# A change to a kernel

A Trainium2 kernel in raw Bass. Each change is traced through the code before it is run; then its result is given, and at the end why.

## The inputs

From the reference program:

~~~python
kernel_name = 'mk_metaformer_d2_conv_nhwc128_5f3189'
~~~

The reference program's inputs, by name, type and shape:

~~~text
x: float32 [64, 56, 56, 128]
L0_conv_qkv_weight: float32 [384, 128]
L0_conv_qkv_bias: float32 [384]
L0_conv_proj_weight: float32 [128, 128]
L0_conv_proj_bias: float32 [128]
L0_conv_rel_bias_table: float32 [169, 4]
L0_ffn_W: float32 [128, 128]
L0_ffn_V: float32 [128, 128]
L0_ffn_gamma: float32 [128]
L0_ffn_beta: float32 [128]
L1_conv_Wf: float32 [128, 128]
L1_conv_bf: float32 [128]
L1_conv_Wi: float32 [128, 128]
L1_conv_bi: float32 [128]
L1_conv_Wd: float32 [128, 128]
L1_conv_bd: float32 [128]
L1_conv_A_real: float32 [64, 7, 7]
L1_conv_A_imag: float32 [64, 7, 7]
L1_conv_B_real: float32 [64, 7, 7]
L1_conv_B_imag: float32 [64, 7, 7]
L1_ffn_gate_w: float32 [64, 128]
L1_ffn_gate_b: float32 [64]
L1_ffn_weight1: float32 [64, 129, 512]
L1_ffn_weight2: float32 [64, 513, 128]
~~~

## The kernel

This version passes the check below. Parts that the changes do not touch are left out, as marked.

~~~python
from contextlib import ExitStack
import numpy as np
import concourse.bass as bass
from concourse import mybir
ALU = mybir.AluOpType
ACT = mybir.ActivationFunctionType
AX = mybir.AxisListType
F32 = mybir.dt.float32
BF16 = mybir.dt.bfloat16
P = 128
C = 128
H = W = 56
S = H * W
T = 2 * W
NT = S // T
GT = 4
NG = NT // GT
WIN = 7
L = WIN * WIN
SHIFT = 3
NW = W // WIN
NH = 4
HD = C // NH
E = 64
HID = 512
OS = 8
TOPK = 8
class Image:
    def __init__(self, idx, half, par):
        self.idx, self.half, self.par = idx, half, par
    def step(self, n):
        idx, par = self.idx + n, (self.par + n) % 2
        half = self.half + (n - par + self.par) // 2
        return Image(idx, half, par)
def wait(eng, sem, value):
    if isinstance(value, int) and value <= 0:
        return
    eng.wait_ge(sem, value)
# ... lines 39 to 51 stand in the diff
                    x1_d, xh_d, gram):
    sems = []
    with ExitStack() as ctx:
        def sb(name, shape, dt=F32):
            return ctx.enter_context(nc.sbuf_tensor(name, shape, dt))
        def ps(name, shape):
            return ctx.enter_context(nc.psum_tensor(name, shape, F32))
        def sem(name):
            s = nc.alloc_semaphore(name)
            sems.append(s)
            return s
        XL = [sb(f"XL{i}", [T, NT, C]) for i in range(2)]
        XR = [sb(f"XR{i}", [T, NT, C]) for i in range(2)]
        XH = [sb(f"XH{i}", [T, NT, C + 1]) for i in range(2)]
        XT = [sb(f"XT{i}", [C, NW, NW, L]) for i in range(2)]
        OTs = [sb(f"OTs{i}", [C, H, W]) for i in range(2)]
        QT = [sb(f"QT{i}", [C, NW * L + 16]) for i in range(2)]
        KB = [sb(f"KB{i}", [C, NW, NH, L]) for i in range(2)]
        Vb = [sb(f"Vb{i}", [P, NW, 2, 66]) for i in range(2)]
        SS = [sb(f"SS{i}", [P, 16, L]) for i in range(2)]
        PP = [sb(f"PP{i}", [P, 4, NH, 64]) for i in range(2)]
        PT = [sb(f"PT{i}", [P, 4, 2, P]) for i in range(2)]
        On = [sb(f"On{i}", [P, 4, C]) for i in range(2)]
        BT = [sb(f"BT{i}", [P, 4, NH, L]) for i in range(2)]
        mx = [sb(f"mx{i}", [P, 16]) for i in range(2)]
        rc = sb("rc", [P, 2, 4, 2])
        wq = sb("wq", [C, 3 * C])
        wp = sb("wp", [C, C])
        ident = sb("ident", [P, P])
        shift = sb("shift", [T, 2, W])
        ones = sb("ones", [P, P])
        qkb = sb("qkb", [C, 3])
        qsb = sb("qsb", [C, 1])
        bvb = sb("bvb", [C, P])
        pbr = sb("pbr", [1, C])
        pbias = sb("pbias", [P, C])
        mk = sb("mk", [P, 4, L])
        rel = sb("rel", [P, NH, L])
        nhalf = sb("nhalf", [T, GT])
        epst = sb("epst", [T, 2, GT])
        st = sb("st", [T, GT, 6])
        mean = [sb(f"mean{i}", [T, GT]) for i in range(2)]
        var = [sb(f"var{i}", [T, GT]) for i in range(2)]
        tmp = sb("tmp", [T, 2, GT])
        rst = [sb(f"rst{i}", [T, GT]) for i in range(2)]
        st2 = sb("st2", [T, GT, 6])
# ... lines 98 to 103 stand in the diff
        pT = ps("pT", [P, 2, 512])
        pX = ps("pX", [P, 512])
        pG = pO[:, 0, 264:264 + C + 1]
        cst = sem("cst"); cst2 = sem("cst2"); ini = sem("ini"); relA = sem("relA")
        relB = sem("relB"); tab = sem("tab"); ctab = sem("ctab"); bvd = sem("bvd"); pbd = sem("pbd")
        pbd2 = sem("pbd2"); zer = sem("zer"); zer2 = sem("zer2"); qsd = sem("qsd"); sh_d = sem("sh_d")
        xl_ld = [sem(f"xl_ld{i}") for i in range(2)]
        xr_ld = [sem(f"xr_ld{i}") for i in range(2)]
        x1_st = [sem(f"x1_st{i}") for i in range(2)]
        xh_st = [sem(f"xh_st{i}") for i in range(2)]
        st_d = sem("st_d"); mo_d = sem("mo_d"); mo2_d = sem("mo2_d"); ag_d = sem("ag_d"); ep_d = sem("ep_d"); rs_d = sem("rs_d"); xn_d = sem("xn_d")
        xt_ps = sem("xt_ps"); xt_sb = sem("xt_sb")
        q_ps = sem("q_ps"); k_ps = sem("k_ps"); q_sb = sem("q_sb"); k_sb = sem("k_sb")
        s_ps = sem("s_ps"); s_add = sem("s_add"); s_mx = sem("s_mx"); s_sub = sem("s_sub"); p_sb = sem("p_sb")
        pt_ps = sem("pt_ps"); pt_sb = sem("pt_sb")
        v_ps = sem("v_ps"); v_sb = sem("v_sb")
# ... lines 120 to 126 stand in the diff
        PROJ = {0: [0, 1], 1: [2], 2: [3], 3: [4], 4: [5], 5: [6]}
        MOM = {s + 1: g for s, g in PROJ.items()}
        GRAM = {s + 2: g for s, g in PROJ.items()}
        UNITS = len(PROJ)
        def bodies(body, eng):
            body(Image(-1, -1, 1), False, False, True)
            body(Image(0, 0, 0), False, True, True)
            body(Image(1, 0, 1), True, True, True)
            if B > 4:
                body(Image(2, 1, 0), True, True, True)
                body(Image(3, 1, 1), True, True, True)
            if B > 6:
                with eng.Fori(0, (B - 6) // 2) as i:
                    body(Image(i * 2 + 4, i + 2, 0), True, True, True)
                    body(Image(i * 2 + 5, i + 2, 1), True, True, True)
            body(Image(B - 2, B // 2 - 1, 0), True, True, True)
            body(Image(B - 1, B // 2 - 1, 1), True, True, False)
            body(Image(B, B // 2, 0), True, False, False)
        block = ctx.enter_context(nc.Block())
        @block.sync
        def _(sp):
            sp.dma_start(wq[:], w_qkvT).then_inc(cst, 16)
            sp.dma_start(wp[:], w_projT).then_inc(cst, 16)
            sp.dma_start(ident[:], ident_d).then_inc(cst, 16)
            sp.dma_start(ones[:], ones_d).then_inc(cst, 16)
            sp.dma_start(qkb[:], qkv_bias.rearrange("(t c) -> c t", t=3), allow_slow_non_contiguous=True).then_inc(cst, 16)
            sp.dma_start(pbr[:], proj_bias.rearrange("(a c) -> a c", a=1)).then_inc(cst, 16)
            sp.dma_start(mk[:], mask).then_inc(cst, 16)
            for b in range(2):
                sp.dma_start(XL[b][:], tokens_of(x, b)).then_inc(xl_ld[b], 16)
            def body(m, prev, main, nxt):
                if main and (nxt or not isinstance(m.idx, int)) and not (isinstance(m.idx, int) and m.idx + 2 >= B):
                    wait(sp, xt_ps, m.idx * NG + NG)
                    sp.dma_start(XL[m.par][:], tokens_of(x, m.idx + 2)).then_inc(xl_ld[m.par], 16)
                if main:
                    wait(sp, x1_st[m.par], m.half * (16 * PIECES))
                    sp.dma_start(XR[m.par][:], tokens_of(x, m.idx)).then_inc(xr_ld[m.par], 16)
                if prev:
                    q = m.step(-1)
                    wait(sp, x1_sb, m.idx * NG)
                    sp.dma_start(tokens_of(x1_d, q.idx), XR[q.par][:]).then_inc(x1_st[q.par], 16)
                    wait(sp, xh_sb, m.idx * NG)
                    sp.dma_start(tokens_of(xh_d, q.idx), XH[q.par][:, :, 0:C]).then_inc(xh_st[q.par], 16)
            bodies(body, sp)
            for i in range(2):
                sp.wait_ge(x1_st[i], B // 2 * 16 * PIECES)
                sp.wait_ge(xh_st[i], B // 2 * 16 * PIECES)
        @block.gpsimd
        def _(pool):
            pool.memset(epst[:, 0, :], 1e-6)
            pool.memset(epst[:, 1, :], 1e-5)
            pool.memset(nhalf[:], -0.5).then_inc(zer2, 1)
            pool.wait_ge(zer2, 1)
            pool.wait_ge(zer, 1)
            for qy in range(WIN):
                for qx in range(WIN):
                    o = (WIN - 1 - qy) * (2 * WIN - 1) + WIN - 1 - qx
                    q = qy * WIN + qx
                    src = bass.AP(tensor=rel_table.tensor, offset=rel_table.offset + o,
                                  ap=[[1, 1], [(2 * WIN - 1) ** 2, NH], [2 * WIN - 1, WIN], [1, WIN]])
                    pool.dma_start(rel[q:q + 1, :, :].rearrange("p h (a b) -> p h a b", a=WIN), src).then_inc(relA, 16)
            pool.wait_ge(relA, 16 * L)
            pool.dma_start(rel[64:64 + L, :, :], rel[0:L, :, :]).then_inc(relB, 16)
            def powers(m, ep_sem, a_sem, r_sem, a, r, base):
                wait(pool, a_sem, base)
                pool.tensor_tensor(r, a, epst[:, m, :], ALU.add).then_inc(ep_sem, 1)
                wait(pool, ep_sem, base)
                pool.tensor_tensor(r, r, nhalf[:, 0:GT], ALU.pow).then_inc(r_sem, 1)
            def body(m, prev, main, nxt):
                n = m.step(1)
                g0 = m.idx * NW
                for wi in range(NW):
                    if nxt and wi < NG:
                        wait(pool, xn_d, n.idx * NG + max(wi - 1, 0))
                        powers(0, ep_d, ag_d, rs_d, var[wi % 2][:], rst[wi % 2][:], n.idx * NG + wi + 1)
                    if main:
                        pool.wait_ge(s_mx, g0 + wi + 1)
                        sv = SS[wi % 2]
                        pool.tensor_tensor(sv[:], sv[:], mx[wi % 2][:].unsqueeze(2).broadcast_to([P, 16, L]),
                                           ALU.subtract).then_inc(s_sub, 1)
                        if wi < NG:
                            if wi == 0:
                                pool.wait_ge(xr_ld[m.par], m.half * (16 * PIECES) + 16 * PIECES)
                                if isinstance(m.idx, int) and m.idx == 0:
                                    pool.wait_ge(pbd2, 1)
                            xr = XR[m.par][:, GT * wi:GT * wi + GT, :]
                            pool.tensor_tensor(xr, xr, pbias[0:T, :].unsqueeze(1).broadcast_to([T, GT, C]),
                                               ALU.add).then_inc(xr_b, 1)
                    if prev and wi in PROJ:
                        for k in PROJ[wi]:
# ... lines 217 to 224 stand in the diff
            for i in range(2):
                dve.memset(QT[i][:], 0.0)
                dve.memset(KB[i][:], 0.0)
                dve.memset(PP[i][:], 0.0)
                dve.memset(Vb[i][:], 0.0).then_inc(ini, 1)
            dve.memset(gram[:], 0.0)
            for i in range(2):
                w = dve.memset(XH[i][:, :, C:C + 1], 1.0)
            w.then_inc(g_z, 1)
            dve.memset(rel[:], 0.0).then_inc(zer, 1)
            dve.wait_ge(ini, 2)
            for i in range(2):
                dve.memset(Vb[i][0:64, :, :, 64:65], 1.0)
                dve.memset(Vb[i][64:P, :, :, 65:66], 1.0).then_inc(ini, 1)
            dve.wait_ge(cst, 16 * 7)
            dve.tensor_scalar(qsb[:], qkb[:, 0:1], float(HD) ** -0.5, None, ALU.mult).then_inc(qsd, 1)
            rows = ident[0:T, 0:T].rearrange("p (r w) -> p r w", r=2)
            dve.tensor_copy(shift[:, :, 0:W - SHIFT], rows[:, :, SHIFT:W])
            dve.tensor_copy(shift[:, :, W - SHIFT:W], rows[:, :, 0:SHIFT]).then_inc(sh_d, 1)
            dve.tensor_copy(bvb[:], qkb[:, 2:3].broadcast_to([C, P])).then_inc(bvd, 1)
            dve.wait_ge(pbd, 1)
            dve.tensor_copy(pbias[:], pV[:, 0:C]).then_inc(pbd2, 1)
            dve.wait_ge(relB, 16)
            for last in range(2):
# ... lines 249 to 261 stand in the diff
                for wi in range(NW):
                    g = g0 + wi
                    if nxt and wi < NG:
                        if wi == 0:
                            dve.wait_ge(xl_ld[n.par], n.half * (16 * PIECES) + 16 * PIECES)
                        wait(dve, rs_d, n.idx * NG + max(wi - 1, 0))
                        wait(dve, xn_d, n.idx * NG + max(wi - 1, 0))
                        stats(XL[n.par][:, GT * wi:GT * wi + GT, :], st, mean[wi % 2][:], var[wi % 2][:],
                              tmp[:, 0, :], st_d, mo_d, ag_d, n.idx * NG + wi + 1)
                    if nxt and wi >= 1:
                        k = wi - 1
                        dve.wait_ge(rs_d, n.idx * NG + k + 1)
                        for t in range(GT):
                            xv = XL[n.par][:, GT * k + t, :]
                            i = dve.tensor_scalar(xv, xv, mean[k % 2][:, t:t + 1], rst[k % 2][:, t:t + 1],
                                                  ALU.subtract, ALU.mult)
                        i.then_inc(xn_d, 1)
                    if main:
                        dve.wait_ge(s_ps, g + 1)
                        wait(dve, p_sb, g - 1)
                        if isinstance(m.idx, int) and g == 0:
                            dve.wait_ge(tab, 8)
                        dve.tensor_tensor(SS[wi % 2][:].rearrange("p (a b) l -> p a (b l)", a=2), pS[:, :, 0:8 * L],
                                          BT[wi == NW - 1][:].rearrange("p (a b) h l -> p a (b h l)", a=2),
                                          ALU.add).then_inc(s_add, 1)
                        dve.wait_ge(s_add, g + 1)
                        dve.tensor_reduce(mx[wi % 2][:], SS[wi % 2][:], AX.X, ALU.max).then_inc(s_mx, 1)
                    if prev and wi in GRAM:
                        u = q.idx * UNITS + list(GRAM).index(wi)
                        dve.wait_ge(g_ps, u + 1)
                        wait(dve, g_sb, u)
                        dve.tensor_tensor(gram[:], gram[:], pG, ALU.add).then_inc(g_sb, 1)
                    if main:
                        dve.wait_ge(v_ps, g + 1)
                        wait(dve, o_ps, g - 1)
                        for o in range(2):
                            i = dve.tensor_copy(Vb[wi % 2][64 * o:64 * o + L, :, :, HD * o:HD * o + HD],
                                                pV[64 * o:64 * o + L, :].rearrange("p (w a d) -> p w a d", w=NW, a=2))
                        i.then_inc(v_sb, 1)
                    if main and not (isinstance(m.idx, int) and g == 0) or (prev and wi == 0):
                        dve.wait_ge(o_ps, g)
                        wait(dve, on_sb, g - 1)
                        dve.reciprocal(rc[:], pO[:, :, 0:264].rearrange("p a (w e) -> p a w e", e=66)[:, :, :, 64:66]
                                       ).then_inc(r_sb, 1)
                        dve.wait_ge(r_sb, g)
                        wait(dve, ot_ps, g - 2)
                        for hp in range(2):
                            i = dve.tensor_tensor(
                                On[(wi + 1) % 2][:, :, 64 * hp:64 * hp + 64].rearrange("p w (h d) -> p w h d", h=2),
                                pO[:, hp, 0:264].rearrange("p (w e) -> p w e", e=66)[:, :, 0:64]
                                .rearrange("p w (h d) -> p w h d", h=2),
                                rc[:, hp, :, :].unsqueeze(3).broadcast_to([P, 4, 2, HD]), ALU.mult)
                        i.then_inc(on_sb, 1)
                    if prev and wi in PROJ:
                        for k in PROJ[wi]:
                            b = q.idx * NG + k
                            dve.wait_ge(pj_ps, b + 1)
                            dve.wait_ge(xr_b, q.idx * NG + NG)
                            n0 = GT * ORDER[k]
                            xv = XR[q.par][:, n0:n0 + GT, :]
                            dve.tensor_tensor(xv, pT[0:T, 1, :].rearrange("p (t c) -> p t c", t=GT), xv,
                                              ALU.add).then_inc(x1_sb, 1)
# ... lines 324 to 343 stand in the diff
        @block.scalar
        def _(act):
            act.wait_ge(qsd, 1)
            act.wait_ge(ini, 4)
            def turn(n, k):
                act.wait_ge(xt_ps, n.idx * NG + k + 1)
                wait(act, v_ps, (n.idx - 1) * NW)
                r0, r1 = 2 * GT * k, 2 * GT * (k + 1)
                cuts = [r0] + [r for r in range(r0 + 1, r1) if (r - SHIFT) % WIN == 0] + [r1]
                for h0, h1 in zip(cuts, cuts[1:]):
                    row, i0 = divmod((h0 - SHIFT) % H, WIN)
                    src = pX[:, W * (h0 - r0):W * (h1 - r0)].rearrange("c (r w k) -> c w r k", w=NW, k=WIN)
                    dst = XT[n.par][:, row, :, :].rearrange("c w (r k) -> c w r k", r=WIN)
                    i = act.copy(dst[:, :, i0:i0 + h1 - h0, :], src)
                i.then_inc(xt_sb, 1)
            def evacuate_qk(g, par):
                act.wait_ge(q_ps, g + 1)
                wait(act, s_ps, g - 1)
                act.activation(QT[par][:, 0:NW * L], pX[:, 0:NW * L], ACT.Identity, bias=qsb[:, 0:1],
                               scale=float(HD) ** -0.5).then_inc(q_sb, 1)
                act.wait_ge(k_ps, g + 1)
                for h in range(NH):
                    r = slice(HD * h, HD * h + HD)
                    i = act.activation(KB[par][r, :, h, :], pV[r, 0:NW * L].rearrange("c (w l) -> c w l", l=L),
                                       ACT.Identity, bias=qkb[r, 1:2])
                i.then_inc(k_sb, 1)
            def body(m, prev, main, nxt):
                n, q = m.step(1), m.step(-1)
                g0 = m.idx * NW
                for wi in range(NW):
                    g = g0 + wi
                    if main and wi + 1 < NW:
                        evacuate_qk(g + 1, (wi + 1) % 2)
                    elif wi == NW - 1 and nxt and main:
                        evacuate_qk(g + 1, 0)
                    if main and not (isinstance(m.idx, int) and g == 0) or (prev and wi == 0):
                        wait(act, o_ps, g - 2)
                        for a in range(2):
                            act.wait_ge(pt_ps, g * 2 - 1 + a)
                            act.copy(PT[(wi + 1) % 2][:, 2 * a:2 * a + 2, :, :].rearrange("p a b c -> p (a b c)"),
                                     pT[:, a, :]).then_inc(pt_sb, 1)
                    if nxt and wi >= 1:
                        turn(n, wi - 1)
                    if (main and not (isinstance(m.idx, int) and g < 2)) or (prev and wi < 2):
                        act.wait_ge(ot_ps, g - 1)
                        im, row = (q, NW - 2 + wi) if wi < 2 else (m, wi - 2)
                        wait(act, pj_ps, (im.idx - 1) * NG)
                        turned = pT[:, 0, :].rearrange("c (w e) -> c w e", w=NW)[:, :, 0:L].rearrange("c w (r k) -> c w r k", r=WIN)
                        r0 = WIN * row + SHIFT
                        for h0, a, e in ((r0, 0, min(WIN, H - r0)), (0, H - r0, WIN)):
                            if a < e:
                                dst = OTs[im.par][:, h0:h0 + e - a, :]
                                act.copy(dst[:, :, SHIFT:SHIFT + W - WIN].rearrange("c r (w k) -> c w r k", w=NW - 1),
                                         turned[:, 0:NW - 1, a:e, :])
# ... lines 398 to 403 stand in the diff
                        act.activation(PP[wi % 2][:].rearrange("p w h k -> p (w h) k")[:, :, 0:L], SS[wi % 2][:],
                                       ACT.Exp).then_inc(p_sb, 1)
                if nxt and not main:
                    evacuate_qk(0, 0)
            bodies(body, act)
        @block.tensor
        def _(pe):
            pe.wait_ge(cst, 16 * 7)
            pe.wait_ge(bvd, 1)
            pe.wait_ge(sh_d, 1)
            pe.wait_ge(g_z, 1)
            pe.matmul(pV[:, 0:C], bvb[:], wp[:], start=True, stop=False)
            pe.matmul(pV[:, 0:C], ones[0:1, :], pbr[:], start=False, stop=True).then_inc(pbd, 1)
            pe.wait_ge(pbd2, 1)
            def windows(im, wi):
                return XT[im.par][:, wi, :, :].rearrange("c w l -> c (w l)")
            def qk(im, wi, g, g_main=True):
                if wi != 2:
                    turned = im.idx * NG + (NG - 1 if wi == 0 and g_main else NG + max(wi - 2, 0))
                    pe.wait_ge(xt_sb, min(turned, B * NG) if isinstance(turned, int) else turned)
                wait(pe, q_sb, g)
                out = pX[:, 0:NW * L]
                pe.matmul(out, wq[:, 0:C], windows(im, wi), start=True, stop=True).then_inc(q_ps, 1)
                wait(pe, v_sb, g - 1)
                wait(pe, k_sb, g)
                out = pV[:, 0:NW * L]
                pe.matmul(out, wq[:, C:2 * C], windows(im, wi), start=True, stop=True).then_inc(k_ps, 1)
            def scores(g, par):
                pe.wait_ge(q_sb, g + 1)
                pe.wait_ge(k_sb, g + 1)
                wait(pe, s_add, g)
                for w in range(NW):
                    p, s = w // 2, w % 2
                    i = pe.matmul(pS[64 * s:64 * s + 64, p // 2, (p % 2) * NH * L:(p % 2 + 1) * NH * L],
                                  QT[par][:, w * L:w * L + 64], KB[par][:, w, :, :].rearrange("c h k -> c (h k)"),
                                  start=True, stop=True)
                i.then_inc(s_ps, 1)
            def turn_probs(g, par):
                pe.wait_ge(p_sb, g + 1)
                wait(pe, ot_sb, g - 1)
                for a in range(2):
# ... lines 445 to 458 left out
                                      wq[:, 2 * C:3 * C].rearrange("c (a b d) -> c a b d", a=2, b=2)[:, :, o, :],
                                      start=True, stop=True)
                i.then_inc(v_ps, 1)
            def turn_x(n, k, g):
                pe.wait_ge(xn_d, n.idx * NG + k + 1)
                wait(pe, xt_sb, n.idx * NG + k)
                wait(pe, q_sb, g)
                for t in range(GT):
                    i = pe.transpose(pX[:, T * t:T * t + T], XL[n.par][:, GT * k + t, :], shift[:].rearrange("p r w -> p (r w)"))
                i.then_inc(xt_ps, 1)
            def weigh(g, par):
                pe.wait_ge(pt_sb, g * 2 + 2)
                pe.wait_ge(v_sb, g + 1)
                wait(pe, on_sb, g)
                for hp in range(2):
                    for w in range(NW):
                        p, s = w // 2, w % 2
                        i = pe.matmul(pO[64 * s:64 * s + 64, hp, 66 * p:66 * p + 66],
                                      PT[par][:, p, hp, 64 * s:64 * s + 64], Vb[par][:, w, hp, :],
                                      start=True, stop=True)
                i.then_inc(o_ps, 1)
            def turn_out(g, par, last_pt):
                pe.wait_ge(on_sb, g + 1)
                wait(pe, pt_sb, last_pt)
                wait(pe, ot_sb, g)
                for p in range(4):
                    i = pe.transpose(pT[:, 0, P * p:P * p + P], On[par][:, p, :], ident[:])
                i.then_inc(ot_ps, 1)
            def body(m, prev, main, nxt):
                n, q = m.step(1), m.step(-1)
                g0 = m.idx * NW
                for wi in range(NW):
                    g = g0 + wi
                    k_issued = main and (wi + 1 < NW or nxt)
                    if main and wi + 1 < NW:
                        qk(m, wi + 1, g + 1)
                    elif main and nxt:
                        qk(n, 0, g + 1)
                    if main:
                        scores(g, wi % 2)
# ... lines 499 to 504 stand in the diff
                                          stop=t == tiles[-1], skip_group_check=True)
                        i.then_inc(g_ps, 1)
                    first = isinstance(m.idx, int) and m.idx == 0
                    older = (main and not (first and wi == 0)) or (prev and wi == 0)
                    if older:
                        done = (m.idx - 1) * NG + (PROJ[min(wi - 1, 5)][-1] + 1 if wi else 0)
                        wait(pe, x1_sb, done)
                        turn_probs(g - 1, (wi + 1) % 2)
                    if main:
                        values(m, wi, g, k_issued)
                    if nxt and wi >= 1:
                        turn_x(n, wi - 1, g + 2 if main else 0)
                    if older:
                        wait(pe, g_sb, (m.idx - 1) * UNITS + sum(s <= wi for s in GRAM))
                        weigh(g - 1, (wi + 1) % 2)
                    if (main and not (first and wi < 2)) or (prev and wi < 2):
                        turn_out(g - 2, wi % 2, g * 2 if main else g0 * 2)
                    if prev and wi in PROJ:
                        for j, k in enumerate(PROJ[wi]):
                            b = q.idx * NG + k
                            if j == 0:
                                last = max(NW - 1 if ORDER[i] in (0, NG - 1) else (2 * GT * ORDER[i] + GT) // WIN
                                           for i in PROJ[wi])
                                pe.wait_ge(ot_sb, q.idx * NW + last + 1)
                                pe.wait_ge(pt_sb, (g if main else g0) * 2)
                            wait(pe, x1_sb, b)
                            for t in range(GT):
                                n0 = GT * ORDER[k] + t
                                i = pe.matmul(pT[0:T, 1, C * t:C * t + C],
                                              OTs[q.par][:, 2 * n0:2 * n0 + 2, :].rearrange("c a b -> c (a b)"), wp[:],
                                              start=True, stop=True)
                            i.then_inc(pj_ps, 1)
                if nxt and not main:
                    qk(n, 0, 0, False)
            bodies(body, pe)
    nc.clear_and_free_semaphores(sems)
    nc.all_engine_barrier()
def scan_phase(nc, B, x1_d, xh_d, gram, w_ffnT, v_ffnT, gamma, beta, w_gates, b_gates, dft, kernA, kernB,
               ident_d, ones_d, x3_d):
    NO = B // OS
# ... lines 545 to 550 left out
    HC = C // 2
    with ExitStack() as ctx:
        def sb(name, shape, dt=F32):
            return ctx.enter_context(nc.sbuf_tensor("s_" + name, shape, dt))
        def ps(name, shape):
            return ctx.enter_context(nc.psum_tensor("s_" + name, shape, F32))
        def sem(name):
            return ctx.enter_context(nc.semaphore("s_" + name))
# ... lines 559 to 571 left out
        half = {n: sb(n, [T, OS, HC]) for n in ("t0", "d0", "t1", "d1", "t2", "d2", "q0", "q1", "q2")}
# ... lines 573 to 591 left out
        mean = sb("mean", [T, OS])
        var = sb("var", [T, OS])
        tmp = sb("tmp", [T, OS])
# ... lines 595 to 612 left out
        g_ps = sem("g_ps"); g_sb = sem("g_sb"); sp_d = sem("sp_d")
# ... lines 614 to 649 left out
        def _(sp):
# ... lines 651 to 673 left out
            def body(j, prep, scan, conv, late):
                n, c = j.step(1), j.step(-1)
                for s in range(SLOTS):
# ... lines 677 to 688 left out
                    if there:
                        t_, b_ = (c.idx * T - T, OS * (NO - 1)) if s == 0 else (c.idx * T, OS * (s - 1))
                        sp.dma_start(x3_d[b_:b_ + OS, bass.ds(t_, T), :].rearrange("b t c -> t b c"),
# ... lines 692 to 697 left out
        def _(pool):
# ... lines 699 to 711 left out
            def body(j, prep, scan, conv, late):
                c = j.step(-1)
                for s in range(SLOTS):
# ... lines 715 to 727 left out
                    if conv and s < NO:
# ... lines 729 to 731 left out
                        pool.tensor_tensor(rst[:], var[:], epst[:, 0:OS], ALU.add).then_inc(ep_d, 1)
# ... lines 733 to 768 left out
        def _(dve):
# ... lines 770 to 774 left out
            dve.tensor_tensor(bres[:, 0, :], brow, bhi[:, 0, :], ALU.subtract).then_inc(bres_d, 1)
# ... lines 776 to 778 left out
            dve.tensor_tensor(bres[:, 1, :], bres[:, 0, :], bhi[:, 1, :], ALU.subtract).then_inc(splt, 1)
# ... lines 780 to 794 left out
            dve.scalar_tensor_tensor(fld[3], pG[2][:, 0:C], 1e-5, fld[1], ALU.add, ALU.subtract).then_inc(dch, 1)
# ... lines 796 to 802 left out
            dve.tensor_tensor(fld[0], bet, fld[0], ALU.subtract).then_inc(dch, 1)
# ... lines 804 to 813 left out
            t0, d0, t1, d1, t2, d2, q0, q1, q2, c1, c2 = (half[n][:] for n in (
                "t0", "d0", "t1", "d1", "t2", "d2", "q0", "q1", "q2", "q2", "t2"))
            def body(j, prep, scan, conv, late):
                c = j.step(-1)
                for s in range(SLOTS):
# ... lines 819 to 838 left out
                    if there:
                        dve.wait_ge(g_sb, o * OS + OS)
# ... lines 841 to 864 left out
                    if conv and s < NO:
# ... lines 866 to 873 left out
                        moments(dve, st, mean[:], var[:], tmp[:], mo_d, oc * 2, ag_d)
# ... lines 875 to 881 left out
                    if conv and s < NO:
# ... lines 883 to 885 left out
                        for i in range(OS):
                            w = dve.tensor_scalar(XN[:, i, :], x2[:, i, :], mean[:, i:i + 1], rst[:, i:i + 1],
                                                  ALU.subtract, ALU.mult)
# ... lines 889 to 892 left out
                    if there:
                        did(dve.scalar_tensor_tensor(q1, q1, -0.25, d1, ALU.add, ALU.subtract))
# ... lines 895 to 898 left out
                        did(dve.scalar_tensor_tensor(c1, q2, -0.25, d2, ALU.add, ALU.subtract))
                    if there:
# ... lines 901 to 905 left out
                        did(dve.scalar_tensor_tensor(q1, q1, 1.0, c2, ALU.add, ALU.subtract))
                        after(16)
                        did(dve.tensor_tensor(c2, c2, d1, ALU.add))
                        did(dve.scalar_tensor_tensor(q0, q0, -0.25, d0, ALU.add, ALU.subtract))
# ... lines 910 to 915 left out
                        did(dve.scalar_tensor_tensor(q0, q0, 1.0, c2, ALU.add, ALU.subtract))
# ... lines 917 to 957 left out
        def _(act):
# ... lines 959 to 961 left out
            t0, d0, t1, d1, t2, d2, q0, q1, q2, c1, c2 = (half[n][:] for n in (
                "t0", "d0", "t1", "d1", "t2", "d2", "q0", "q1", "q2", "q2", "t2"))
            def body(j, prep, scan, conv, late):
                n, c = j.step(1), j.step(-1)
                for s in range(SLOTS):
# ... lines 967 to 971 left out
                    for k in range(K):
                        if scan:
# ... lines 974 to 977 left out
                            act.activation(U[j.par][:, t, :], pW[t // R % 2][:, B * (t % R):B * (t % R) + B], ACT.Tanh,
                                           bias=zb[:, 0:1], scale=0.5).then_inc(u_sb, 1)
# ... lines 980 to 985 left out
                        if there and k == 1:
                            needs(3)
                            act.activation(t1, t0, ACT.Square).then_inc(am, 1)
                            act.activation(q0, t0, ACT.Square, bias=cols[0:T, 1:2]).then_inc(am, 1)
# ... lines 990 to 995 left out
                        if scan and s == SLOTS - 2 and k == 3:
                            act.wait_ge(mag_d, j.idx + 1)
                            act.activation(sc_[:], sa[:], ACT.Tanh, scale=0.5).then_inc(th_d, 1)
                        if there and k == 5:
                            needs(8)
                            act.activation(q1, t1, ACT.Square, bias=cols[0:T, 1:2]).then_inc(am, 1)
                            act.activation(t2, t1, ACT.Square).then_inc(am, 1)
                        if conv_s and k == 5:
                            for a, bank in enumerate((pN, pX)):
                                act.wait_ge(n_ps, oc * 2 + a + 1)
                                wait(act, g_ps, oc * OS)
                                act.copy(XNT[:, Q * a:Q * a + Q, :].rearrange("c b t -> c (b t)"),
                                         bank[:, 0:Q * T]).then_inc(n_sb, 1)
                        if there and k == 6:
                            needs(9)
                            act.activation(q2, t2, ACT.Square, bias=cols[0:T, 1:2]).then_inc(am, 1)
                        if there and k == K - 1:
                            needs(23)
                            act.activation(t1, c2, ACT.Identity, bias=cols[0:T, 0:1], scale=-1.0).then_inc(am, 1)
                        if conv_s and k > K - OS:
                            for i in range(k - (K - OS) - 1, OS if k == K - 1 else k - (K - OS)):
                                act.wait_ge(g_ps, oc * OS + i + 1)
# ... lines 1018 to 1020 left out
                                act.activation(TG[s % 2][:, i, :], pG[i % 3][0:T, 0:2 * C], ACT.Tanh, scale=0.5)
                                act.copy(Z[:, i, :], pG[i % 3][0:T, 2 * C:3 * C]).then_inc(g_sb, 1)
                    if conv_s:
                        act.wait_ge(g_sb, oc * OS + OS)
                        act.activation(Dl[:], Z[:], ACT.Abs).then_inc(sp_d, 1)
                        act.wait_ge(sp_d, oc * 3 + 1)
                        act.activation(Dl[:], Dl[:], ACT.Exp, scale=-1.0).then_inc(sp_d, 1)
                        act.wait_ge(sp_d, oc * 3 + 2)
                        act.activation(Dl[:], Dl[:], ACT.Ln, bias=cols[0:T, 0:1]).then_inc(sp_d, 1)
            chunks(body, act)
        @block.tensor
        def _(pe):
# ... lines 1033 to 1055 left out
            def body(j, prep, scan, conv, late):
# ... lines 1057 to 1059 left out
                for s in range(SLOTS):
                    oc = c.idx * NO + s
                    conv_s = conv and s < NO
                    for k in range(K):
# ... lines 1064 to 1104 left out
                        if conv_s and k >= K - OS:
                            for i in (k - (K - OS),):
                                if i % Q == 0:
                                    pe.wait_ge(n_sb, oc * 2 + i // Q + 1)
                                wait(pe, g_sb, oc * OS + max(i - 2, 0))
                                pe.matmul(pG[i % 3][0:T, 0:3 * C], XNT[:, i, :], wg[:], start=True, stop=False,
                                          skip_group_check=True)
                                pe.matmul(pG[i % 3][0:T, 0:3 * C], ones3[:], b3[:], start=False, stop=True,
                                          skip_group_check=True).then_inc(g_ps, 1)
            chunks(body, pe)
def expert_phase(nc, B, x3_d, gate_wT, gate_b, w1, b1, w2, ident_d, ones_d, wm_d, po_d, ox_d, out):
    NP = B // 2
    G = GT * T
    with ExitStack() as ctx:
        def sb(name, shape, dt=F32):
            return ctx.enter_context(nc.sbuf_tensor("e_" + name, shape, dt))
        def ps(name, shape):
            return ctx.enter_context(nc.psum_tensor("e_" + name, shape, F32))
        def sem(name):
            return ctx.enter_context(nc.semaphore("e_" + name))
# ... lines 1125 to 1137 left out
        with ExitStack() as rt:
            def sb(name, shape, dt=F32):
                return rt.enter_context(nc.sbuf_tensor("r_" + name, shape, dt))
            def ps(name, shape):
                return rt.enter_context(nc.psum_tensor("r_" + name, shape, F32))
            def sem(name):
                return rt.enter_context(nc.semaphore("r_" + name))
# ... lines 1145 to 1157 left out
            mean = [sb(f"mean{o}", [T, NT]) for o in range(2)]
            var = [sb(f"var{o}", [T, NT]) for o in range(2)]
            tmp = sb("tmp", [T, NT])
# ... lines 1161 to 1202 left out
            def _(pool):
# ... lines 1204 to 1206 left out
                def body(m, one, two):
                    if one:
                        for o in range(2):
# ... lines 1210 to 1212 left out
                            pool.tensor_tensor(rst[o][:], var[o][:], epst[:], ALU.add).then_inc(ep_d, 1)
                            pool.wait_ge(ep_d, b + 1)
                            pool.tensor_tensor(rst[o][:], rst[o][:], nhalf[:], ALU.pow).then_inc(rs_d, 1)
                    if two:
                        pool.wait_ge(er_d, m.idx)
                        pool.tensor_tensor(Ex[:], Ex[:], Lr[:], ALU.subtract).then_inc(df_d, 1)
                pairs(body, pool)
            @block.vector
            def _(dve):
                def body(m, one, two):
# ... lines 1223 to 1227 left out
                    for o in range(2):
                        b = m.idx * 2 + o
                        if one:
                            dve.wait_ge(x_ld[m.par][o], m.half * 16 + 16)
# ... lines 1232 to 1241 left out
                        if one:
# ... lines 1243 to 1245 left out
                            moments(dve, st, mean[o][:], var[o][:], tmp[:], mo_d, b * 2, ag_d)
# ... lines 1247 to 1249 left out
                    if one:
                        for o in range(2):
                            b = m.idx * 2 + o
                            dve.wait_ge(rs_d, b + 1)
                            for t in range(NT):
                                v = X[m.par][o][:, t, :]
                                w = dve.tensor_scalar(v, v, mean[o][:, t:t + 1], rst[o][:, t:t + 1], ALU.subtract,
# ... lines 1257 to 1274 left out
            def _(act):
                act.wait_ge(cst, 80)
                def body(m, one, two):
                    if two:
# ... lines 1279 to 1284 left out
                        act.activation(Ex[:], lg[:], ACT.Exp, bias=nm[:, 0:1], accum_out=zs[:, 0:1]).then_inc(ex_d, 1)
                        act.wait_ge(lr_d, q + 1)
                        act.activation(Lr[:], Lr[:], ACT.Exp, bias=nm[:, 0:1]).then_inc(er_d, 1)
                    if one:
                        for k in range(NG):
# ... lines 1290 to 1296 left out
                            act.activation(Lg[m.par][:, G * k:G * k + G], pL[k % 2][:, 0:G], ACT.Identity,
                                           bias=gb[:, 0:1]).then_inc(l_sb, 1)
# ... lines 1299 to 1337 left out
        with ExitStack() as ex:
            def sb(name, shape, dt=F32):
                return ex.enter_context(nc.sbuf_tensor("x_" + name, shape, dt))
            def ps(name, shape):
                return ex.enter_context(nc.psum_tensor("x_" + name, shape, F32))
            def sem(name):
                return ex.enter_context(nc.semaphore("x_" + name))
# ... lines 1345 to 1384 left out
            def _(pe):
                pe.wait_ge(po_ld, 16)
                def body(m, one, two):
                    if one:
                        pe.wait_ge(w_ld[m.par], m.half * 64 + 64)
# ... lines 1390 to 1404 left out
            def _(act):
                def body(m, one, two):
                    if one:
                        act.wait_ge(h_ps, m.idx + 1)
                        wait(act, z_ps, m.idx - 1)
                        for k in range(NH4):
                            w = act.activation(Hs[m.par][:, k, :], pH[m.par][:, B * k:B * k + B], ACT.Gelu,
                                               bias=B1[m.par][:, k:k + 1])
# ... lines 1413 to 1415 left out
            def _(dve):
                def body(m, one, two):
                    if two:
# ... lines 1419 to 1421 left out
                        wait(dve, ox_st[p], q.half * 16)
# ... lines 1423 to 1433 left out
        with ExitStack() as sc:
            def sb(name, shape, dt=F32):
                return sc.enter_context(nc.sbuf_tensor("c_" + name, shape, dt))
            def ps(name, shape):
                return sc.enter_context(nc.psum_tensor("c_" + name, shape, F32))
            def sem(name):
                return sc.enter_context(nc.semaphore("c_" + name))
# ... lines 1441 to 1457 left out
            def _(sp):
                def body(m):
# ... lines 1460 to 1464 left out
                    wait(sp, o_st[m.par], m.half * 32)
# ... lines 1466 to 1480 left out
            def _(pe):
                def body(m):
                    pe.wait_ge(w_ld[m.par], m.half * 32 + 32)
# ... lines 1484 to 1495 left out
            def _(dve):
                def body(m):
                    for o in range(2):
                        dve.wait_ge(x_ld[m.par][o], m.half * 16 + 16)
# ... lines 1500 to 1570 left out
~~~

## The check

Each version is built for the chip and then run in the instruction-level simulator with its race detector on. The run must end, and the outputs must be finite and agree with the reference within bounds. A version can fail by a data race, a semaphore race, a deadlock, NaN or inf, wrong values, a read of memory that it has not written, or a refusal by the build. The simulator fills memory that was never written with NaN and refuses most reads of bytes that still belong to an earlier tile.

## Change 1, to the kernel above

~~~diff
--- before.py
+++ after.py
@@ -39,13 +39,13 @@
 def tokens_of(dram, b):
     return dram[bass.ds(b, 1)].rearrange("a (n r) w c -> (a r w) n c", r=2)
 PIECES = 1
-def moments(dve, halves, mean, var, tmp, sem, base, done):
+def moments(dve, halves, mean, var, tmp, sem, base, done, sign=0.5):
     dve.tensor_tensor(mean, halves[:, :, 1], halves[:, :, 4], ALU.add)
     dve.tensor_tensor(tmp, halves[:, :, 1], halves[:, :, 4], ALU.subtract)
     dve.tensor_tensor(var, halves[:, :, 2], halves[:, :, 5], ALU.add).then_inc(sem, 1)
     dve.wait_ge(sem, base + 1)
     dve.scalar_tensor_tensor(tmp, tmp, 0.25, tmp, ALU.mult, ALU.mult)
-    dve.tensor_scalar(mean, mean, 0.5, None, ALU.mult).then_inc(sem, 1)
+    dve.tensor_scalar(mean, mean, sign, None, ALU.mult).then_inc(sem, 1)
     dve.wait_ge(sem, base + 2)
     dve.scalar_tensor_tensor(var, var, 1.0 / C, tmp, ALU.mult, ALU.add).then_inc(done, 1)
 def attention_phase(nc, B, x, w_qkvT, qkv_bias, w_projT, proj_bias, rel_table, mask, ident_d, ones_d,
@@ -98,6 +98,7 @@
         mean2 = sb("mean2", [T, NG, GT])
         var2 = sb("var2", [T, NG, GT])
         rs2 = sb("rs2", [T, NG, GT])
+        nm2 = sb("nm2", [T, NG, GT])
         pS = ps("pS", [P, 2, 512])
         pO = ps("pO", [P, 2, 512])
         pV = ps("pV", [P, 512])
@@ -120,7 +121,7 @@
         o_ps = sem("o_ps"); r_sb = sem("r_sb"); on_sb = sem("on_sb")
         ot_ps = sem("ot_ps"); ot_sb = sem("ot_sb")
         xr_b = sem("xr_b"); pj_ps = sem("pj_ps"); x1_sb = sem("x1_sb")
-        st2_d = sem("st2_d"); ag2_d = sem("ag2_d"); ep2_d = sem("ep2_d"); rs2_d = sem("rs2_d"); xh_sb = sem("xh_sb")
+        st2_d = sem("st2_d"); ag2_d = sem("ag2_d"); ep2_d = sem("ep2_d"); rs2_d = sem("rs2_d"); pw2_d = sem("pw2_d"); xh_sb = sem("xh_sb")
         g_ps = sem("g_ps"); g_sb = sem("g_sb"); g_z = sem("g_z")
         N_CST = 9
         ORDER = [1, 2, 3, 4, 5, 0, 6]
@@ -217,8 +218,10 @@
                             b = (m.idx - 1) * NG + k
                             if k < NG:
                                 wait(pool, xh_sb, b + 1 - NG)
-                            powers(1, ep2_d, ag2_d, rs2_d, var2[:, k, :],
+                            powers(1, ep2_d, ag2_d, pw2_d, var2[:, k, :],
                                    rs2[:, k, :], b + 1)
+                            pool.wait_ge(pw2_d, b + 1)
+                            pool.tensor_tensor(nm2[:, k, :], mean2[:, k, :], rs2[:, k, :], ALU.mult).then_inc(rs2_d, 1)
             bodies(body, pool)
         @block.vector
         def _(dve):
@@ -249,13 +252,13 @@
                 for p in range(4):
                     mm = mk[:, 2 * last + (p == 3), :].unsqueeze(1).broadcast_to([P, NH, L])
                     dve.tensor_tensor(BT[last][:, p, :, :], rel[:], mm, ALU.add).then_inc(tab, 1)
-            def stats(xv, s_, m_, v_, t_, s_sem, mo_sem, a_sem, base):
+            def stats(xv, s_, m_, v_, t_, s_sem, mo_sem, a_sem, base, sign=0.5):
                 wait(dve, a_sem, base - 1)
                 for t in range(GT):
                     i = dve.bn_stats(s_[:, t, :], xv[:, t, :])
                 i.then_inc(s_sem, 1)
                 wait(dve, s_sem, base)
-                moments(dve, s_, m_, v_, t_, mo_sem, (base - 1) * 2, a_sem)
+                moments(dve, s_, m_, v_, t_, mo_sem, (base - 1) * 2, a_sem, sign)
             def body(m, prev, main, nxt):
                 n, q = m.step(1), m.step(-1)
                 g0 = m.idx * NW
@@ -324,20 +327,7 @@
                             dve.wait_ge(x1_sb, b + 1)
                             wait(dve, rs2_d, b + 1 - NG)
                             wait(dve, xh_sb, b + 1 - NG)
-                            stats(xv, st2, mean2[:, k, :], var2[:, k, :], tmp[:, 1, :], st2_d, mo2_d, ag2_d, b + 1)
-                    if prev and wi in MOM:
-                        for k in MOM[wi]:
-                            b = q.idx * NG + k
-                            dve.wait_ge(rs2_d, b + 1)
-                            if k == 0:
-                                wait(dve, xh_st[q.par], q.half * (16 * PIECES))
-                                wait(dve, g_ps, (q.idx - 1) * UNITS)
-                            for t in range(GT):
-                                n0 = GT * ORDER[k] + t
-                                i = dve.tensor_scalar(XH[q.par][:, n0, 0:C], XR[q.par][:, n0, :],
-                                                      mean2[:, k, t:t + 1], rs2[:, k, t:t + 1],
-                                                      ALU.subtract, ALU.mult)
-                            i.then_inc(xh_sb, 1)
+                            stats(xv, st2, mean2[:, k, :], var2[:, k, :], tmp[:, 1, :], st2_d, mo2_d, ag2_d, b + 1, -0.5)
             dve.wait_ge(g_z, 1)
             bodies(body, dve)
             dve.wait_ge(g_sb, B * UNITS)
@@ -398,6 +388,17 @@
                                 act.copy(dst[:, :, SHIFT + W - WIN:W], turned[:, NW - 1, a:e, 0:WIN - SHIFT])
                                 i = act.copy(dst[:, :, 0:SHIFT], turned[:, NW - 1, a:e, WIN - SHIFT:WIN])
                         i.then_inc(ot_sb, 1)
+                    if prev and wi in MOM:
+                        for k in MOM[wi]:
+                            act.wait_ge(rs2_d, q.idx * NG + k + 1)
+                            if k == 0:
+                                wait(act, xh_st[q.par], q.half * (16 * PIECES))
+                                wait(act, g_ps, (q.idx - 1) * UNITS)
+                            for t in range(GT):
+                                n0 = GT * ORDER[k] + t
+                                i = act.activation(XH[q.par][:, n0, 0:C], XR[q.par][:, n0, :], ACT.Identity,
+                                                   bias=nm2[:, k, t:t + 1], scale=rs2[:, k, t:t + 1])
+                            i.then_inc(xh_sb, 1)
                     if main:
                         act.wait_ge(s_sub, g + 1)
                         wait(act, pt_ps, g * 2 - 2)
@@ -499,6 +500,7 @@
                     if prev and wi in GRAM:
                         pe.wait_ge(xh_sb, q.idx * NG + GRAM[wi][-1] + 1)
                         wait(pe, on_sb, g - 1 if main else g0)
+                        wait(pe, g_sb, q.idx * UNITS + list(GRAM).index(wi))
                         tiles = [GT * ORDER[k] + t for k in GRAM[wi] for t in range(GT)]
                         for t in tiles:
                             i = pe.matmul(pG, XH[q.par][:, t, 0:C], XH[q.par][:, t, :], start=t == tiles[0],
~~~

### Trace

1. The diff, hunk by hunk.
- `moments` gains `sign=0.5`, which scales `mean`; the callers in the other phases keep the default.
- A new SBUF tensor `nm2` of shape [T, NG, GT].
- A new semaphore `pw2_d`.
- Pool: the power signals `pw2_d`; a new multiply writes `nm2[:, k, :]` from `mean2` and `rs2` and signals `rs2_d`.
- `stats` hands `sign` on.
- DVE: the second `stats` call gets -0.5; the MOM block (writes `XH`, reads `XR`, `mean2`, `rs2`, signals `xh_sb`) goes.
- ACT: the MOM block appears as Identity with `bias=nm2`, `scale=rs2`.
- PE: the Gram block on `pG` gains a wait on `g_sb`.

2. Values and legality. NT = 28, NG = 7, NW = 8, UNITS = 6. `mean2` becomes -mean, `nm2` = -mean·rstd, and the Trainium skill (ScalarE: Activation LUTs) gives func(scale·in + bias), so the result is (x - mean)·rstd. `var` uses `tmp`, not `mean`. Scale and bias as per-partition pointers are legal there; all operands are fp32 SBUF on partitions 0..111. Pool touches only SBUF. `nm2` adds 112 bytes per partition.

3. Pool chain. With b = (m.idx-1)·7 + k: wait `xh_sb >= b+1-7`, wait `ag2_d >= b+1`, add, power (`pw2_d` +1), wait `pw2_d >= b+1`, multiply (`rs2_d` +1). Both counters reach b+1 once per group. Is `mean2` written before the multiply? In `moments` the mean scaling increments `mo2_d`, DVE waits `base + 2`, and only then the `var` instruction increments `ag2_d`, which Pool awaited. The rewrite of `nm2[:, k]` one image later stands behind `xh_sb >= b+1-7`, ACT's read of the same k. DVE rewrites `mean2[:, k]` behind `wait(dve, rs2_d, b + 1 - NG)`, now the completion of the multiply.

4. ACT's accesses. It reads `XR` after `rs2_d >= b+1`, which follows `ag2_d`, which follows `dve.wait_ge(x1_sb, b + 1)`. Writes of `XH[q.par]` wait `xh_st >= 16·q.half` (images 0 and 1: none; image 2: 16, the store of image 0) and `g_ps >= (q.idx-1)·6` (image 2: 6, all Gram reads of image 0). The store and the Gram matmuls still wait on `xh_sb`. Can the reload of `XR[m.par]` for image m overtake ACT's read for image m-2? In body m-1 SP waits `xh_sb >= (m-1)·7`, all groups of image m-2, before it enters body m and issues the load.

5. Waits that left DVE: `rs2_d`, `xh_st`, `g_ps`, and the fact that `xh_sb` implied DVE's progress. Formerly the Gram matmul at wi waited for an `xh_sb` from DVE's trip wi-1, issued after that trip's `gram` add. The new wait replaces this: m = 1, wi = 2 gives 0 (skipped), wi = 3 gives 1, wi = 7 gives 5; m = 2, wi = 2 gives 6. The matmul for unit u waits until the add of unit u-1 has read `pG`.

6. Bank 0 of `pO`. `pG` is `pO[:, 0, 264:393]`; DVE reads `pO[:, :, 0:264]` in the reciprocal and the `On` multiplies. The Trainium skill (PSUM — Partial Sum Buffer) states that two engines in one bank and quadrant collide even on disjoint columns. The Gram matmul at wi waits `on_sb >= g-1`. DVE's trip wi waits `o_ps >= g` and raises `on_sb` to g, so g-1 is the end of trip wi-1's reads. Trip wi's reads need `weigh(g-1)`, which PE issues after the Gram matmuls and after `g_sb >= (m.idx-1)·6 + sum(s <= wi for s in GRAM)`, the add of this unit. These waits are unchanged and, together with the new wait of step 5, keep the bank to one engine at a time.

7. Deadlock in a full body, m = 1, g = 8 + wi. The new dependency: PE's Gram at wi needs ACT's MOM at wi-1, which needs Pool's PROJ at wi-2, which needs DVE's PROJ at wi-2, which needs PE's `pj_ps` at wi-2. What precedes MOM on ACT in trip j = wi-1?
- `evacuate_qk(g+1)` needs `q_ps`, `k_ps` from the start of PE's trip j.
- The `PT` copies need `turn_probs(g-1)` of PE's trip j.
- `turn` needs `turn_x` of trip j; the `OTs` copies need `ot_ps >= g-1`, `turn_out(g-2)` of trip j.
All lie in PE's trip j, before the Gram of j+1.

8. Does anything in PE's trip j wait on ACT work placed after MOM(j)? Only the Exp of g follows it; `turn_probs(g)` needs `p_sb >= g+1` in trip j+1. The PROJ wait on `ot_sb` at wi = 0 has ORDER 1, 2, last = (16+4)//7 = 2, so `ot_sb >= 3`; wi = 4 has ORDER[5] = 0, last = 7, `ot_sb >= 8`, produced in ACT's trip 1 of this body before MOM(1). `pt_sb >= 2g` comes early in ACT's trip wi.
Pool's PROJ at j-1 follows `s_mx >= g` and the first power of that trip, both from DVE trips no later than j-1. DVE's trip j-1 waits `p_sb >= g-2`, Exp two trips back, and `xh_sb >= b+1-7`, the previous image. DVE no longer blocks on `rs2_d` in-trip. Every edge points to an earlier trip or an earlier place in the same trip.

9. ACT's k = 0 waits. `xh_st[q.par]` for q = 2 in body 3: SP issues that store in body 1 after `xh_sb >= 7`. `g_ps >= 6` is reached at PE's wi = 7 of body 1. Both are long past.

10. Last body, m = B, `prev` only. PE wi = 0: `turn_probs`, `weigh`, `turn_out`, then PROJ k = 0, 1. ACT wi = 1: `OTs` copy after `ot_ps >= g0`, from PE's wi = 1 `turn_out`, then MOM k = 0, 1 with `rs2_d` from Pool's wi = 0. PE wi = 2 waits `xh_sb >= 7(B-1)+2`, met. Here no `weigh` stands between Gram units, and the new `g_sb` wait is the only order between the add of unit u-1 and the matmul of u; DVE's add needs only `g_ps >= u`. MOM covers wi 1..6, k = 0..6, so `xh_sb` ends at 7B as SP expects.

11. Semaphores. `xh_sb` has one producer (ACT), `rs2_d` and `pw2_d` one (Pool). `pw2_d` goes through `sem`, so it is cleared with the rest; it is one of 256 hardware semaphores. `values` and part of `turn_probs` (lines 445 to 458) are left out and are not touched. ACT's neighbours, the `OTs` copies and the Exp, share no bytes with `XH`, `XR` or `nm2`. On DVE, `tmp[:, 1, :]` and `st2` are guarded by `wait(dve, a_sem, base - 1)` inside `stats`.

12. Weighing. No certain or possible fault was found. The riskiest access is the Gram matmul into `pG`, which lost its implied order behind DVE's add; `wait(pe, g_sb, q.idx * UNITS + list(GRAM).index(wi))` closes it. The next is ACT's read of `nm2`, closed by `act.wait_ge(rs2_d, q.idx * NG + k + 1)`. The version should pass.

Verdict before the run: it passes the check (chance of passing: 85 in 100).

### Result

The version passed the check. It also gave the right result on a Trainium2 chip.

## Why change 1 passed

A near version failed with a data race:

~~~text
PsumBankConflict: PSUM bank conflict (core 0): DVE READ(pO) and the earlier PE WRITE(pO) both use PSUM bank 2, partitions 0-31, and nothing orders them: the earlier instruction is PE instruction #32998 and engine DVE is only synchronized with PE instructions through #32990.
Prior Instruction I-13102 :  PE Matmult out=[dt.float32@pO_set+264:[[1024, 128], [1, 129]]] in=[dt.float32@XH1_set+1935:[[3612, 112], [1, 129]], dt.float32@XH1_set+1935:[[3612, 112], [1, 128]]] start_tensor_calc=False stop_tensor_calc=True tile_size=(128, 128) tile_position=(0, 0)  update:S[g_ps]++1
[cut]
~~~

From that version to this one:

~~~diff
--- before.py
+++ after.py
@@ -501,4 +501,5 @@
                         pe.wait_ge(xh_sb, q.idx * NG + GRAM[wi][-1] + 1)
                         wait(pe, on_sb, g - 1 if main else g0)
+                        wait(pe, g_sb, q.idx * UNITS + list(GRAM).index(wi))
                         tiles = [GT * ORDER[k] + t for k in GRAM[wi] for t in range(GT)]
                         for t in tiles:
~~~

The MOM block used to sit on DVE, which also runs `dve.tensor_tensor(gram[:], gram[:], pG, ALU.add)`. PE's `pe.wait_ge(xh_sb, ...)` before the Gram matmuls of trip wi awaited an increment from DVE's trip wi-1, behind that trip's add, and that protected `pG`. With `xh_sb` raised by ACT the link is gone.

In a full body the unchanged `g_sb` wait before `weigh` still holds PE behind the add. In the last body `older` is true only at wi = 0 and `on_sb >= g0` is already met, so only the new `wait(pe, g_sb, q.idx * UNITS + list(GRAM).index(wi))` keeps the next unit's matmuls behind the previous add.

The near version lacks that line. Its message names I-13102, a matmul into `pO_set+264`, 129 columns, from `XH1`, with `S[g_ps]++1`: the last matmul of a Gram unit. `XH1` fits image B-1, parity 1 in `bodies`. The DVE instruction is cut; it is likely the add of the preceding unit, synchronized only through #32990.

The rule is in the message and in the Trainium skill (PSUM — Partial Sum Buffer): two engines in one bank and quadrant need an order, or, if both are there at once, the chip raises a collision and reads can go wrong. The near version on a chip: not run.

The trace in hindsight. The forecast was right. Steps 5 and 10 decided it: step 5 saw the order that left DVE with `xh_sb`, and step 10 placed the exposure in the last body; the near version's conflict on `pO` agrees. Step 10's "PE wi = 0: `turn_probs`, `weigh`, `turn_out`, then PROJ k = 0, 1" holds. Step 11's "share no bytes with `XH`, `XR` or `nm2`" holds too: the `OTs` copies and the Exp touch only `pT`, `OTs`, `SS` and `PP`. Steps 7 and 8 rested partly on the left-out waits of `values`; the run's end settles the deadlock doubt. The chip result supports pointer `scale` with pointer `bias` in step 2.

To carry over. When the producer of a semaphore moves to another engine, list what the old engine had finished before each increment, since waiters may have relied on it. Test each lost order in the tail body too, where blocks that re-establish it in steady state, such as `weigh`, are skipped.
